# A change to a kernel

A Trainium2 kernel in raw Bass. Each change is traced through the code before it is run; then its result is given, and at the end why.

## The kernel

This version passes the check below. Parts that the changes do not touch are left out, as marked.

~~~python
from contextlib import ExitStack
import concourse.bass as bass
from concourse import mybir
F32 = mybir.dt.float32
F32R = mybir.dt.float32r
BF16 = mybir.dt.bfloat16
FP16 = mybir.dt.float16
I32 = mybir.dt.int32
U32 = mybir.dt.uint32
ALU = mybir.AluOpType
ACT = mybir.ActivationFunctionType
AX_X = mybir.AxisListType.X
P = 128
KIB = 1024
class Chain:
    def __init__(self, eng, sem):
        self.eng, self.sem, self.n = eng, sem, 0
    def __call__(self, ins):
        self.n = self.n + 1
        ins.then_inc(self.sem, 1)
        self.eng.wait_ge(self.sem, self.n)
def gps_layer(nc, x, src, dst, W1, b1, gamma, beta, W2, b2, WqT, bq, WkT, bk, WvT, bv, WoT, bo,
              rwT, w1T, fb1, w2T, fb2, out):
    T, D = x.shape
    NB = -(-T // P)
    TP = NB * P
    LAST = T - (NB - 1) * P
    KC = D // P
    H = 8
    DH = D // H
    NPAIR = H // 2
    TILES = [(c, min(512, TP - c)) for c in range(0, TP, 512)]
    KTILES = [(c, min(512, T - c)) for c in range(0, T, 512)]
    CW = T + 1
    CTILES = [(c, min(512, CW - c)) for c in range(0, CW, 512)]
    NT = len(TILES)
    E = src.shape[0]
    EP = max(p for p in range(1, P + 1) if E % p == 0)
    EC = E // EP
    SC = 4 * P
    NSC = -(-E // SC) + NB
    NSC += NSC % 2
    NCH = 4 * NSC
    NE = rwT.shape[1]
    F = w1T.shape[1]
    FC = F // P
    CAP = 512
    NG = H * NB
    EPS_K, EPS_LN = 1e-6, 1e-5
    q_dram = nc.dram_tensor("q_scratch", [2, D, TP], F32, kind="Internal").ap()
    k_dram = nc.dram_tensor("k_scratch", [2, D, TP], F32, kind="Internal").ap()
    v_dram = nc.dram_tensor("v_scratch", [P, H, NB * P], F32, kind="Internal").ap()
    e_dram = nc.dram_tensor("edge_scratch", [P * NCH, 2], I32, kind="Internal").ap()
    with ExitStack() as ctx:
        def sb(name, shape, dt):
            return ctx.enter_context(nc.sbuf_tensor(name, shape, dt))
        def sem(name):
            return ctx.enter_context(nc.semaphore(name))
        ident = sb("ident", [P, P], F32)
        ones_m = sb("ones_m", [P, P], F32)
        mask_a = sb("mask_a", [P, P], F32)
        mask_b = sb("mask_b", [P, P], F32)
        head_ones = sb("head_ones", [P, P], F32)
        before = sb("before", [P, P], F32)
        iota_f = sb("iota_f", [P, P], F32)
        iota_h = sb("iota_h", [P, TP], FP16)
        ln_mv = sb("ln_mv", [P, NB, 2], F32)
        ln_st = sb("ln_st", [P, NB, 6], F32)
        rstd = sb("rstd", [P, NB], F32)
        nt_a = sb("nt_a", [P, NB], F32)
        nt_i = sb("nt_i", [P, NB], I32)
        rowsum = sb("rowsum", [P, NG], F32)
# ... lines 73 to 75 left out
        deg = sb("deg", [P, NB], F32)
# ... lines 77 to 89 left out
        def at(name, kib, shape, dt):
            return nc.alloc_sbuf_tensor_at(name, shape, dt, offset=arena_base + int(kib * KIB))
        H1 = at("H1", 177, [P, NB, D], F32)
        VV = at("VV", 0, [P, H, NB, P], F32R)
        XT = [at("xt_hi", 40, [P, KC, TP], F32R), at("xt_lo", 60, [P, KC, TP], F32R)]
        WH = [[at(f"w{r}_{'hl'[k]}", 80 + 16 * r + 8 * k, [P, KC, D], F32R) for k in range(2)] for r in range(2)]
        WRAW = [at(f"wraw{r}", 112 + 8 * r, [P, KC, D], F32) for r in range(2)]
        X = at("X", 128, [P, NB, D], F32)
        QF = [at(f"qf{r}", 128 + 15 * r, [P, TP], F32) for r in range(2)]
        QH = [at(f"qh{r}", 133 + 15 * r, [P, TP], F32R) for r in range(2)]
        QL = [at(f"ql{r}", 138 + 15 * r, [P, TP], F32R) for r in range(2)]
# ... lines 101 to 120 left out
        QS = [at(f"qs{r}", 0 + 20 * r, [P, 2, TP], F32R) for r in range(2)]
        KS = [at(f"ks{r}", 10 + 20 * r, [P, TP], F32R) for r in range(2)]
        VS = [at(f"vs{r}", 15 + 20 * r, [P, NB, P], F32R) for r in range(2)]
        PT = [[at(f"pt{r}{'hl'[k]}", 40 + 20 * r + 10 * k, [P, NB, 2 * P], F32R) for k in range(2)] for r in range(2)]
        SN = [at(f"sn{r}", 80 + 5 * r, [P, T], F32) for r in range(2)]
        PR = [at(f"pr{r}", 90 + 5 * r, [P, TP], F32) for r in range(2)]
        OP = at("OP", 100, [P, NPAIR, TP], F32)
        OM = at("OM", 120, [P, NPAIR, TP], F32)
        ON = [at("on_hi", 40, [P, NPAIR, TP], F32R), at("on_lo", 60, [P, NPAIR, TP], F32R)]
        WO = [at("wo_hi", 0, [P, KC, D], F32R), at("wo_lo", 8, [P, KC, D], F32R)]
        WO_RAW = at("wo_raw", 140, [P, KC, D], F32)
# ... lines 132 to 134 left out
        ACC = at("ACC", 157, [P, NB, D], F32)
        CT = at("CT", 105, [P, NB, TP], F32)
        CTR = at("CTR", 105, [P, NB, TP], F32R)
        OHS = [at(f"ohs{r}", 80 + 2.5 * r, [P, TP], BF16) for r in range(8)]
        OHD = [at(f"ohd{r}", 28 + 0.25 * r, [P, P], BF16) for r in range(8)]
        e_load = at("e_load", 24, [P, NCH, 2], I32)
        e_df = at("e_df", 26, [P, NCH], F32)
        oh_dist = [at(f"oh_dist{r}", 16 + 2.5 * r, [P, TP], BF16) for r in range(2)]
        e_sf = at("e_sf", 27, [P, NCH], F32)
        HS = [at("hs_hi", 60, [P, NB, D], F32R), at("hs_lo", 80, [P, NB, D], F32R)]
        G = at("G", 16, [P, KC, TP], F32)
        roots_t = at("roots_t", 100, [1, TP], F32)
        dinv_all = at("dinv_all", 36, [P, TP], F32)
        GR = [at("gr_hi", 177, [P, KC, TP], F32R), at("gr_lo", 16, [P, KC, TP], F32R)]
# ... lines 149 to 153 left out
        XN = [at(f"xn{r}", kib, [P, D], F32) for r, kib in enumerate((36, 38, 3, 5))]
        X2T = [at("x2t_hi", 177, [P, KC, TP], F32R), at("x2t_lo", 40, [P, KC, TP], F32R)]
        RW_RAW = at("rw_raw", 0, [P, KC, NE], F32)
        RW = [at("rw_hi", 1, [P, KC, NE], F32R), at("rw_lo", 2, [P, KC, NE], F32R)]
# ... lines 158 to 162 left out
        LG = at("LG", 100, [P, NB, NE], F32)
        EL = at("EL", 102.5, [P, NB, NE], F32)
        MK = at("MK", 29, [P, NB, NE], F32)
        MR = at("MR", 31.5, [P, NB, NE], F32)
# ... lines 167 to 170 left out
        HF = at("HF", 105, [P, FC, TP], F32)
        HFH = [at("hf_hi", 115, [P, FC, TP], F32R), at("hf_lo", 125, [P, FC, TP], F32R)]
        PS = ctx.enter_context(nc.psum_tensor("PS", [P, 8, 512], F32))
# ... lines 174 to 234 left out
        xr_in = sem("xr_in")
        xr_b = sem("xr_b")
        wo_ps = sem("wo_ps")
        acc_done = sem("acc_done")
        e_ready = sem("e_ready")
        oh_dve = sem("oh_dve")
        oh_dist_done = sem("oh_dist_done")
        oh_act = sem("oh_act")
        ct_ps = sem("ct_ps")
        ct_add = sem("ct_add")
        ct_ready = [sem("ct_ready_even"), sem("ct_ready_odd")]
        dd_ready = sem("dd_ready")
        dr_ps = sem("dr_ps")
        dr_done = sem("dr_done")
        hs_hi = sem("hs_hi")
        hs_lo = sem("hs_lo")
        g_ps = sem("g_ps")
# ... lines 252 to 285 left out
        def blk(b):
            return slice(b * P, (b + 1) * P)
        PARTS = [(0, 4), (4, NB)]
        def pt_banks(b0, b1):
            return ps_flat[:, 3 * 512 + b0 * P:3 * 512 + b1 * P].rearrange("p (b t) -> p b t", b=b1 - b0)
        def row_bcast(v):
            return v.rearrange("(a n) -> a n", a=1).to_broadcast([P, v.shape[0]])
        def w_view(w):
            return w.rearrange("(c p) n -> p c n", p=P)
        @block.sync
        def _(sp):
# ... lines 297 to 316 left out
            def load_head(h, slot):
                rows = bass.ds(h * DH, DH)
                for half in range(2):
                    part = slice(half * DH, (half + 1) * DH)
                    sp.dma_start(QS[slot][part, :, :].bitcast(F32),
                                 q_dram[:, rows, :].rearrange("l d t -> d l t")).then_inc(stack_in[slot], 16)
                    sp.dma_start(KS[slot][part, :].bitcast(F32), k_dram[half, rows, :]).then_inc(stack_in[slot], 16)
                sp.dma_start(VS[slot][:, :, :].bitcast(F32).rearrange("p b d -> p (b d)"),
                             v_dram[:, bass.ds(h, 1), :].rearrange("p a n -> p (a n)")).then_inc(stack_in[slot], 16)
            sp.wait_ge(v_lo, NB)
            sp.dma_start(v_dram, VV[:, :, :, :].bitcast(F32).rearrange("p h b d -> p h (b d)")).then_inc(v_out, 16)
# ... lines 328 to 361 left out
        def _(gp):
            link = Chain(gp, pool)
            nc.gpsimd.memset(X[:, NB - 1, :], 0.0).then_inc(x_pad, 1)
            nc.gpsimd.memset(e_fill[:, :], -1).then_inc(fill_set, 1)
            nc.gpsimd.memset(ones_c[:, :], 1.0)
            nc.gpsimd.memset(ones_m[:, :], 1.0)
# ... lines 368 to 376 left out
            nc.gpsimd.affine_select(out=ident[:, :], in_=ident[:, :], compare_op=ALU.not_equal, fill=1.0,
                                    base=0, pattern=[[-1, P]], channel_multiplier=1)
            nc.gpsimd.affine_select(out=before[:, :], in_=before[:, :], compare_op=ALU.is_gt, fill=0.0,
                                    base=0, pattern=[[1, P]], channel_multiplier=-1)
            nc.gpsimd.iota(iota_f[:, :], pattern=[[1, P]], base=0, channel_multiplier=0,
                           allow_small_or_imprecise_dtypes=True)
            nc.gpsimd.iota(iota_h[:, :], pattern=[[1, TP]], base=0, channel_multiplier=0,
                           allow_small_or_imprecise_dtypes=True).then_inc(const_done, 1)
            gp.wait_ge(fill_out, 64)
            gp.wait_ge(scat_ready, 1)
            for c in range(EC):
                nc.gpsimd.indirect_dma_start(
                    out=e_dram, out_offset=bass.IndirectOffsetOnAxis(ap=pos_i[:, c:c + 1], axis=0),
                    in_=pairs[:, c, :], in_offset=None).then_inc(scat_done, 16)
            gp.wait_ge(edges_placed, 1)
            gp.wait_ge(h1_done, NB)
            gp.wait_ge(ks_ps, 1)
            gp.wait_ge(qk_out[0], 32 * NPAIR)
            gp.wait_ge(qk_out[1], 32 * NPAIR)
            nc.gpsimd.memset(ACC[:, NB - 1, :], 0.0).then_inc(x_pad, 1)
            gp.wait_ge(x_pad, 2)
            gp.dma_start(ACC[:, 0:NB - 1, :], x[0:(NB - 1) * P, :].rearrange("(b p) d -> p b d", p=P)).then_inc(xr_in, 16)
# ... lines 399 to 404 left out
            nc.gpsimd.affine_select(out=head_rows[:, :], in_=head_rows[:, :], compare_op=ALU.is_ge, fill=0.0,
                                    base=DH - 1, pattern=[[-1, D]], channel_multiplier=DH).then_inc(head_rows_done, 1)
            gp.wait_ge(xr_in, 48)
            nc.gpsimd.tensor_tensor(ACC[:, :, :], ACC[:, :, :], bo_all[:, None, :].to_broadcast([P, NB, D]),
                                    ALU.add).then_inc(xr_b, 1)
            for p in range(NPAIR - 1):
                gp.wait_ge(o_out, NB * (p + 1))
                nc.gpsimd.tensor_tensor(OP[:, p, :], OP[:, p, :], OM[:, p, :], ALU.add).then_inc(o_sum, 1)
            gp.wait_ge(wo_lo, 1)
            gp.wait_ge(xr_b, 1)
            nc.gpsimd.memset(CT[:, 7:NB, :], 0.0)
            gp.wait_ge(o_sum, NPAIR)
            nc.gpsimd.memset(CT[:, 3:7, :], 0.0)
            gp.wait_ge(on_lo, NPAIR * NT)
            link(nc.gpsimd.memset(CT[:, 0:3, :], 0.0))
            for b in range(NB):
                nc.gpsimd.tensor_copy(CT[:, b, b * P:(b + 1) * P], ident[:, :]).then_inc(ct_add, 1)
        def one(ap3):
            return ap3.rearrange("p a d -> p (a d)")
        @block.scalar
        def _(act):
            def xt_high(b):
                act.wait_ge(xt_ps, b + 1)
                nc.scalar.activation(XT[0][:, :, bass.ds(b * P, P)],
                                     PS[:, bass.ds(b % 2, 1), :].rearrange("p a (c t) -> p (a c) t", c=KC),
                                     ACT.Copy).then_inc(xt_hi, 1)
            def v_high(b):
                act.wait_ge(v_biased, b + 1)
                nc.scalar.activation(VV[:, :, bass.ds(b, 1), 0:DH].rearrange("p h a d -> p (h a) d"),
                                     vt[:, bass.ds(b % 2, 1), :].rearrange("p a (h d) -> p (a h) d", h=H),
                                     ACT.Copy).then_inc(v_hi, 1)
            xt_high(0)
            xt_high(1)
            for n in range(2):
                act.wait_ge(w_in[n], 16)
                nc.scalar.activation(WH[n][0][:, :, :], WRAW[n][:, :, :], ACT.Copy).then_inc(w_hi, 1)
            with act.Fori(0, NB - 2) as b:
                v_high(b)
# ... lines 443 to 445 left out
            for n in range(2):
                act.wait_ge(w_in[n + 2], 16)
                act.wait_ge((v_ps, h1_ps)[n], NB)
                nc.scalar.activation(WH[n][0][:, :, :], WRAW[n][:, :, :], ACT.Copy).then_inc(w_hi, 1)
            act.wait_ge(bias_in, 16 * 7)
            act.wait_ge(xn_ready, NB)
            act.wait_ge(xt_ps, NB)
            for j in range(2 * NPAIR):
# ... lines 454 to 459 left out
                for t, (c0, w) in enumerate(TILES):
# ... lines 461 to 463 left out
                    nc.scalar.activation(QH[j % 2][:, c0:c0 + w], PS[:, n % 4, 0:w], ACT.Relu,
                                         bias=bias).then_inc(qk_act, 1)
            def exp_step(p, i):
                g = p * (2 * NB) + i
                act.wait_ge(s_neg, g + 1)
                if not (first(p) and i < 2):
                    act.wait_ge(pt_ps, g * 2 - 2)
                nc.scalar.activation(PR[i % 2][:, 0:T], SN[i % 2][:, :], ACT.Exp, scale=-1.0,
                                     bias=negmax[:, i % 2:i % 2 + 1],
                                     accum_out=rowsum[:, bass.ds(g, 1)]).then_inc(p_exp, 1)
            def hi_step(p, i):
                g = p * (2 * NB) + i
                if i % 2 == 0 and not (first(p) and i < 4):
                    act.wait_ge(av_done, p * NB + i // 2 - 1)
                for part, (b0, b1) in enumerate(PARTS):
                    act.wait_ge(pt_ps, g * 2 + (part + 1))
                    nc.scalar.activation(PT[i // 2 % 2][0][:, b0:b1, (i % 2) * P:(i % 2 + 1) * P], pt_banks(b0, b1),
                                         ACT.Copy).then_inc(pt_hi, 1)
            def out_step(p, k):
                a, m = ((OP, OM) if k < NB // 2 else (OM, OP))
                cols = slice((k % (NB // 2)) * 2 * P, (k % (NB // 2) + 1) * 2 * P)
                act.wait_ge(av_done, p * NB + k + 1)
                keep, move = ((slice(0, DH), slice(DH, P)) if k < NB // 2 else (slice(DH, P), slice(0, DH)))
                nc.scalar.activation(one(OP[keep, bass.ds(p, 1), cols]), PS[keep, 6 + k % 2, 0:2 * P], ACT.Copy)
                nc.scalar.activation(one(OM[keep, bass.ds(p, 1), cols]), PS[move, 6 + k % 2, 0:2 * P],
                                     ACT.Copy).then_inc(o_out, 1)
            def first(p):
                return type(p) is int and p == 0
# ... lines 492 to 512 left out
            act.wait_ge(wo_in, 16)
            nc.scalar.activation(WO[0][:, :, :], WO_RAW[:, :, :], ACT.Copy).then_inc(wo_hi, 1)
            act.wait_ge(rt_ps, 1)
            nc.scalar.activation(sums_t[:, :], ps_flat[0:H, 3 * 512:3 * 512 + TP], ACT.Copy).then_inc(rt_done, 1)
            act.wait_ge(av_done, NG // 2)
            for t, (c0, w) in enumerate(TILES):
                for p in range(NPAIR):
                    act.wait_ge(on_f, NPAIR * t + p + 1)
                    nc.scalar.activation(ON[0][:, p, c0:c0 + w], OP[:, p, c0:c0 + w], ACT.Copy).then_inc(on_hi, 1)
            def one_hot(i, par, wait=True):
                nc.scalar.activation(oh_dist[par][:, 0:T], iota_h[:, 0:T], ACT.Abs, scale=-1.0,
                                     bias=e_sf[:, bass.ds(i * 4 + 3, 1)]).then_inc(oh_dist_done, 1)
                act.wait_ge(oh_dist_done, i + 1)
                if wait:
                    act.wait_ge(ct_ps, i - 1)
                nc.scalar.activation(OHS[4 * par + 3][:, 0:T], oh_dist[par][:, 0:T], ACT.Relu, scale=-1.0,
                                     bias=ones_m[:, 0:1]).then_inc(oh_act, 1)
            act.wait_ge(e_ready, 1)
            one_hot(0, 0, wait=False)
            one_hot(1, 1, wait=False)
            act.wait_ge(w2_in, 32)
            nc.scalar.activation(W2H[0][:, :, :], W2_RAW[:, :, :], ACT.Copy).then_inc(w2_hi, 1)
            with act.Fori(1, NSC // 2) as k:
                one_hot(k * 2, 0)
                one_hot(k * 2 + 1, 1)
            act.wait_ge(ct_add, NB + NSC)
            act.wait_ge(dd_ready, 1)
            for b in range(NB):
                if b % 2 == 0:
                    nc.scalar.activation(CTR[:, b, :], CT[:, b, :], ACT.Copy).then_inc(ct_ready[0], 1)
                nc.scalar.activation(HS[0][:, b, :], H1[:, b, :], ACT.Copy, scale=dinv[:, b:b + 1]).then_inc(hs_hi, 1)
                if b == 0:
                    act.wait_ge(rt_ps, 2)
                    nc.scalar.activation(roots_t[:, :], ps_flat[0:1, 5 * 512:5 * 512 + TP], ACT.Copy).then_inc(rt_done, 1)
                if 2 <= b < 2 + NT:
                    c0, w = TILES[b - 2]
                    act.wait_ge(dr_ps, b - 1)
                    nc.scalar.activation(dinv_all[:, c0:c0 + w], PS[:, 6 + (b - 2) % 2, 0:w], ACT.Copy).then_inc(dr_done, 1)
            act.wait_ge(hs_lo, NB)
            for c in range(KC):
                act.wait_ge(bn_done, max(c, 1))
                scale, bias = small[:, c:c + 1], small[:, KC + c:KC + c + 1]
                nc.scalar.activation(GR[0][:, c, :], G[:, c, :], ACT.Relu, scale=scale, bias=bias)
                nc.scalar.activation(G[:, c, :], G[:, c, :], ACT.Relu, scale=scale, bias=bias).then_inc(gr_relu, 1)
            act.wait_ge(g_ps, KC * NT)
            with act.Fori(0, NB) as b:
                act.wait_ge(h2_b, b + 1)
                nc.scalar.activation(one(H2[0][:, bass.ds(b, 1), :]), one(ht[:, bass.ds(b % 2, 1), :]), ACT.Copy,
                                     scale=dinv[:, bass.ds(b, 1)]).then_inc(h2_hi, 1)
            act.wait_ge(f_in, 64)
            for raw, hi in ((RW_RAW, RW[0]), (F1_RAW, F1[0]), (F2_RAW, F2[0])):
                nc.scalar.activation(hi[:, :, :], raw[:, :, :], ACT.Copy).then_inc(f_hi, 1)
            def x2t_high(b):
                act.wait_ge(x2t_ps, b + 1)
                nc.scalar.activation(X2T[0][:, :, blk(b)], PS[:, 2 + b % 2, :].rearrange("p (c t) -> p c t", c=KC),
                                     ACT.Copy).then_inc(x2t_hi, 1)
            def gelu(t, f):
                n, (c0, w) = FC * t + f, TILES[t]
                act.wait_ge(u_ps, n + 1)
                nc.scalar.activation(HF[:, f, c0:c0 + w], PS[:, (6, 7, 0)[n % 3], 0:w], ACT.Gelu,
                                     bias=fb1_sb[:, f:f + 1]).then_inc(u_gelu, 1)
                act.wait_ge(u_gelu, n + 1)
                nc.scalar.activation(HFH[0][:, f, c0:c0 + w], HF[:, f, c0:c0 + w], ACT.Copy).then_inc(u_hi, 1)
            for b in range(8):
                x2t_high(b)
# ... lines 578 to 590 left out
        def _(ve):
            V = nc.vector
            link = Chain(ve, dve)
            def rsqrt(out_t, in_t, n):
                t, ti = nt_a[:, 0:n], nt_i[:, 0:n]
                link(V.tensor_scalar(ti, in_t.bitcast(I32), 1, None, ALU.logical_shift_right))
                link(V.tensor_scalar(out_t.bitcast(I32), ti, float(-0x5F3759DF), -1.0, ALU.add, ALU.mult))
                for _ in range(3):
                    link(V.scalar_tensor_tensor(t, out_t, -0.5, out_t, ALU.mult, ALU.mult))
                    link(V.tensor_tensor(t, t, in_t, ALU.mult))
                    link(V.scalar_tensor_tensor(out_t, t, 1.5, out_t, ALU.add, ALU.mult))
# ... lines 602 to 615 left out
            def layernorm_1(b0, b1):
                layernorm(b0, b1, lambda b: X[:, b, :], lambda b: X[:, b, :], lambda b: None,
                          lambda b: ve.wait_ge(x_in[b], 16), xn_ready)
            layernorm_1(0, 2)
            layernorm_1(2, 6)
            def weight_low(n):
                ve.wait_ge(w_hi, n + 1)
                V.tensor_tensor(WH[n % 2][1][:, :, :], WRAW[n % 2][:, :, :], WH[n % 2][0][:, :, :].bitcast(F32),
                                ALU.subtract).then_inc(w_lo, 1)
            def xt_low(b):
                ve.wait_ge(xt_hi, b + 1)
                V.tensor_tensor(XT[1][:, :, bass.ds(b * P, P)],
                                PS[:, bass.ds(b % 2, 1), :].rearrange("p a (c t) -> p (a c) t", c=KC),
                                XT[0][:, :, bass.ds(b * P, P)].bitcast(F32), ALU.subtract).then_inc(xt_lo, 1)
            def v_bias(b):
                ve.wait_ge(v_ps, b + 1)
                V.tensor_tensor(one(vt[:, bass.ds(b % 2, 1), :]), one(PS[:, bass.ds(b % 2 + 2, 1), :]), bv_all[:, :],
                                ALU.add).then_inc(v_biased, 1)
            def h1_bias(b):
                ve.wait_ge(h1_ps, b + 1)
                V.tensor_tensor(one(H1[:, bass.ds(b, 1), :]), one(PS[:, bass.ds(b % 2 + 4, 1), :]), b1_all[:, :],
                                ALU.add).then_inc(h1_done, 1)
            def v_low(b):
                ve.wait_ge(v_hi, b + 1)
                V.tensor_tensor(VV[:, :, bass.ds(b, 1), DH:P].rearrange("p h a d -> p (h a) d"),
                                vt[:, bass.ds(b % 2, 1), :].rearrange("p a (h d) -> p (a h) d", h=H),
                                VV[:, :, bass.ds(b, 1), 0:DH].rearrange("p h a d -> p (h a) d").bitcast(F32),
                                ALU.subtract).then_inc(v_lo, 1)
# ... lines 644 to 652 left out
            def bucket_total(b):
                V.tensor_scalar(e_mask[:, :], e_bf[:, :], iota_f[0:EP, b:b + 1], None, ALU.is_equal, ALU.add,
                                accum_out=e_tot[0:EP, b:b + 1]).then_inc(etot_ready, 1)
# ... lines 656 to 681 left out
            def edge_offsets():
                ve.wait_ge(epre_ready, 1)
                link(V.tensor_copy(e_cnti[:, :], PS[:, 7, 64:64 + NB]))
                link(V.tensor_scalar(e_cnt[:, :], e_cnti[:, :], float(SC - 1), None, ALU.add))
                link(V.tensor_copy(e_cnti[:, :], e_cnt[:, :]))
                link(V.tensor_scalar(e_cnti[:, :], e_cnti[:, :], 9, None, ALU.logical_shift_right))
                link(V.tensor_copy(e_nsc[:, :], e_cnti[:, :]))
                link(V.tensor_tensor_scan(e_end[:, :], ones_c[:, 0:NB], e_nsc[:, :], 0.0, ALU.mult, ALU.add))
                link(V.tensor_tensor(e_base[:, :], e_end[:, :], e_nsc[:, :], ALU.subtract))
                link(V.tensor_scalar(e_base[:, :], e_base[:, :], float(SC), -1.0, ALU.mult, ALU.add))
                link(V.tensor_tensor(e_base[:, :], PS[:, 7, 0:NB], e_base[:, :], ALU.add))
                link(V.memset(e_pos[:, :], 0.0))
            def edge_bucket(b):
                link(V.tensor_scalar(e_mask[:, :], e_bf[:, :], iota_f[0:EP, b:b + 1], None, ALU.is_equal))
                link(V.tensor_tensor_scan(e_cum[:, :], ones_c[0:EP, 0:EC], e_mask[:, :], 0.0, ALU.mult, ALU.add))
                link(V.scalar_tensor_tensor(e_cum[:, :], e_cum[:, :], e_base[0:EP, b:b + 1], e_mask[:, :],
                                            ALU.add, ALU.mult))
                link(V.tensor_tensor(e_pos[:, :], e_pos[:, :], e_cum[:, :], ALU.add))
            def edge_places():
                link(V.tensor_copy(e_tmp[:, :], e_pos[:, :]))
                link(V.tensor_scalar(pos_i[:, :], e_tmp[:, :], 2, P - 1, ALU.logical_shift_right, ALU.bitwise_and))
                link(V.tensor_scalar(pos_i[:, :], pos_i[:, :], float(NCH), None, ALU.mult))
                link(V.tensor_scalar(e_bkt[:, :], e_tmp[:, :], 9, 2, ALU.logical_shift_right, ALU.logical_shift_left))
                link(V.tensor_tensor(pos_i[:, :], pos_i[:, :], e_bkt[:, :], ALU.add))
                link(V.tensor_scalar(e_tmp[:, :], e_tmp[:, :], 3, None, ALU.bitwise_and))
                link(V.tensor_tensor(pos_i[:, :], pos_i[:, :], e_tmp[:, :], ALU.add))
                link(V.tensor_scalar(pairs[:, :, 0], e_dst[:, :], P - 1, None, ALU.bitwise_and))
                V.tensor_copy(pairs[:, :, 1], e_src[:, :]).then_inc(scat_ready, 1)
            def superchunk_offsets():
                link(V.memset(e_acc[:, :], 0.0))
                for b in range(NB):
                    link(V.scalar_tensor_tensor(e_acc[:, :], iota_f[0:1, 0:NSC], e_end[0:1, b:b + 1], e_acc[:, :],
                                                ALU.is_ge, ALU.add))
                link(V.tensor_scalar(e_acc[:, :], e_acc[:, :], float(NB - 1), float(TP), ALU.min, ALU.mult))
                V.tensor_copy(bkt_row[:, :], e_acc[:, :]).then_inc(edges_placed, 1)
                ve.wait_ge(edges_placed, 1)
            EDGE_J = (NB + 1) // 2
# ... lines 719 to 737 left out
            def first(p):
                return type(p) is int and p == 0
            def neg_step(p, i):
                g = p * (2 * NB) + i
                ve.wait_ge(s_ready, g + 1)
                if not (first(p) and i < 2):
                    ve.wait_ge(p_exp, g - 1)
                V.tensor_scalar(SN[i % 2][:, :], ps_flat[:, 0:T], negr[:, bass.ds(g, 1)], None, ALU.mult, ALU.min,
                                accum_out=negmax[:, i % 2:i % 2 + 1]).then_inc(s_neg, 1)
            def lo_step(p, i):
                g = p * (2 * NB) + i
                q = slice((i % 2) * P, (i % 2 + 1) * P)
                for part, (b0, b1) in enumerate(PARTS):
                    ve.wait_ge(pt_hi, g * 2 + (part + 1))
                    V.tensor_tensor(PT[i // 2 % 2][1][:, b0:b1, q], pt_banks(b0, b1),
                                    PT[i // 2 % 2][0][:, b0:b1, q].bitcast(F32), ALU.subtract).then_inc(pt_lo, 1)
            def att_steps(p):
                for i in range(2 * NB):
                    neg_step(p, i)
                    if i > 0:
                        lo_step(p, i - 1)
                    elif not first(p):
                        lo_step(p - 1, 2 * NB - 1)
# ... lines 761 to 772 left out
            def normalise(t, p):
                n, (c0, w) = NPAIR * t + p, TILES[t]
                ve.wait_ge(r_ps, n + 1)
                V.tensor_tensor(OP[:, p, c0:c0 + w], PS[:, n % 3, 0:w], OP[:, p, c0:c0 + w], ALU.mult).then_inc(on_f, 1)
            def normal_low(t, p):
                n, (c0, w) = NPAIR * t + p, TILES[t]
                ve.wait_ge(on_hi, n + 1)
                V.tensor_tensor(ON[1][:, p, c0:c0 + w], OP[:, p, c0:c0 + w], ON[0][:, p, c0:c0 + w].bitcast(F32),
                                ALU.subtract).then_inc(on_lo, 1)
            steps = [(t, p) for t in range(NT) for p in range(NPAIR)]
            for n, (t, p) in enumerate(steps):
                normalise(t, p)
                if n == 1:
                    ve.wait_ge(wo_hi, 1)
                    V.tensor_tensor(WO[1][:, :, :], WO_RAW[:, :, :], WO[0][:, :, :].bitcast(F32),
                                    ALU.subtract).then_inc(wo_lo, 1)
                if n > 0:
                    normal_low(*steps[n - 1])
            normal_low(*steps[-1])
            ve.wait_ge(edges_back, 16)
            V.tensor_copy(e_df[:, :], e_load[:, :, 0])
            V.tensor_copy(e_sf[:, :], e_load[:, :, 1]).then_inc(e_ready, 1)
            ve.wait_ge(e_ready, 1)
            ve.wait_ge(r_ps, NPAIR * NT)
            for oh in OHS:
                V.memset(oh[:, T:CW], 1.0)
            ct_flat = CT[:, :, :].rearrange("p b t -> p (b t)")
            def one_hots(i, par, wait=True):
                if wait:
                    ve.wait_ge(ct_ps, i - 1)
                for j in range(4):
                    col = bass.ds(i * 4 + j, 1)
                    if j < 3:
                        V.tensor_scalar(OHS[4 * par + j][:, 0:T], iota_h[:, 0:T], e_sf[:, col], None, ALU.is_equal)
                    V.tensor_scalar(OHD[4 * par + j][:, :], iota_h[:, 0:P], e_df[:, col], None,
                                    ALU.is_equal).then_inc(oh_dve, 1)
            def add_counts(i, par):
                off = ve.value_load(bkt_row[0:1, bass.ds(i, 1)], min_val=0, max_val=(NB - 1) * TP)
                ve.wait_ge(ct_ps, i + 1)
                ve.wait_ge(ct_add, i + NB)
                V.tensor_tensor(ct_flat[:, bass.ds(off, CW)], ps_flat[:, par * 2048:par * 2048 + CW],
                                ct_flat[:, bass.ds(off, CW)], ALU.add).then_inc(ct_add, 1)
            one_hots(0, 0, wait=False)
            one_hots(1, 1, wait=False)
            ve.wait_ge(xr_b, 1)
            with ve.Fori(0, NB) as b:
                ve.wait_ge(wo_ps, b + 1)
                V.tensor_tensor(one(ACC[:, bass.ds(b, 1), :]), one(PS[:, bass.ds(b % 4 + 4, 1), :]),
                                one(ACC[:, bass.ds(b, 1), :]), ALU.add).then_inc(acc_done, 1)
            ve.wait_ge(ct_add, NB)
            add_counts(0, 0)
            one_hots(2, 0)
# ... lines 825 to 828 left out
                one_hots(k * 2 + 2, 0)
                add_counts(k * 2 + 1, 1)
            one_hots(NSC - 1, 1)
            add_counts(NSC - 2, 0)
            add_counts(NSC - 1, 1)
            ve.wait_ge(ct_add, NB + NSC)
            link(V.tensor_scalar(deg[:, :], CT[:, :, T], 1.0, None, ALU.add))
            rsqrt(dinv[:, :], deg[:, :], NB)
            V.tensor_copy(deg[:, :], dinv[:, :]).then_inc(dd_ready, 1)
            for b in range(NB):
                if b % 2 == 1:
                    V.tensor_copy(CTR[:, b, :], CT[:, b, :]).then_inc(ct_ready[1], 1)
                ve.wait_ge(hs_hi, b + 1)
                V.scalar_tensor_tensor(HS[1][:, b, :], H1[:, b, :], dinv[:, b:b + 1], HS[0][:, b, :].bitcast(F32),
                                       ALU.mult, ALU.subtract).then_inc(hs_lo, 1)
            ve.wait_ge(w2_hi, 1)
            V.tensor_tensor(W2H[1][:, :, :], W2_RAW[:, :, :], W2H[0][:, :, :].bitcast(F32), ALU.subtract).then_inc(w2_lo, 1)
            ve.wait_ge(dr_done, NT)
            def channel_stats(c):
                for t, (c0, w) in enumerate(TILES):
                    n = NT * c + t
                    ve.wait_ge(g_ps, n + 1)
                    V.tensor_tensor(G[:, c, c0:c0 + w], PS[:, n % 8, 0:w], dinv_all[:, c0:c0 + w],
                                    ALU.mult).then_inc(g_done, 1)
                ve.wait_ge(g_done, NT * (c + 1))
                for t, (c0, w) in enumerate(KTILES):
                    last = V.bn_stats(ln_st[:, t, :], G[:, c, c0:c0 + w])
                link(last)
                link(V.bn_aggr(ln_mv[:, c, :], ln_st[:, 0:NT, :]))
            def batch_norm(c0, c1):
                c, cb = slice(c0, c1), slice(KC + c0, KC + c1)
                link(V.tensor_scalar(var_c[:, c], ln_mv[:, c, 1], EPS_LN, None, ALU.add))
                rsqrt(rstd[:, c], var_c[:, c], c1 - c0)
                link(V.tensor_tensor(small[:, c], gamma_sb[:, c], rstd[:, c], ALU.mult))
                link(V.tensor_tensor(small[:, cb], ln_mv[:, c, 0], small[:, c], ALU.mult))
                V.tensor_tensor(small[:, cb], beta_sb[:, c], small[:, cb], ALU.subtract).then_inc(bn_done, 1)
            def relu_low(c):
                ve.wait_ge(gr_relu, c + 1)
                V.tensor_tensor(GR[1][:, c, :], G[:, c, :], GR[0][:, c, :].bitcast(F32), ALU.subtract).then_inc(gr_lo, 1)
            channel_stats(0)
            channel_stats(1)
# ... lines 870 to 878 left out
            def h2_bias(b):
                ve.wait_ge(h2_ps, b + 1)
                V.tensor_tensor(one(ht[:, bass.ds(b % 2, 1), :]), one(PS[:, bass.ds((b + 4) % 8, 1), :]), b2_all[:, :],
                                ALU.add).then_inc(h2_b, 1)
            def h2_low(b):
                ve.wait_ge(h2_hi, b + 1)
                V.scalar_tensor_tensor(one(H2[1][:, bass.ds(b, 1), :]), one(ht[:, bass.ds(b % 2, 1), :]),
                                       dinv[:, bass.ds(b, 1)], one(H2[0][:, bass.ds(b, 1), :]).bitcast(F32),
                                       ALU.mult, ALU.subtract).then_inc(h2_lo, 1)
            h2_bias(0)
            h2_bias(1)
# ... lines 890 to 898 left out
            def x2_add(b):
                ve.wait_ge(a2_ps, b + 1)
                V.scalar_tensor_tensor(ACC[:, b, :], PS[:, (6, 7, 0, 1)[b % 4], :], dinv[:, b:b + 1], ACC[:, b, :],
                                       ALU.mult, ALU.add).then_inc(x2_done, 1)
            def x2t_low(b):
                ve.wait_ge(x2t_hi, b + 1)
                V.tensor_tensor(X2T[1][:, :, blk(b)], PS[:, 2 + b % 2, :].rearrange("p (c t) -> p c t", c=KC),
                                X2T[0][:, :, blk(b)].bitcast(F32), ALU.subtract).then_inc(x2t_lo, 1)
            def layernorm_2(b0, b1):
                layernorm(b0, b1, lambda b: ACC[:, b, :], lambda b: XN[b % 4][:, :],
                          lambda b: ve.wait_ge(x2t_ps, b - 3) if b >= 4 else None,
                          lambda b: ve.wait_ge(x2_done, b + 1), xn2_ready)
            def hidden_low(t):
                c0, w = TILES[t]
                for f in range(FC):
                    ve.wait_ge(u_hi, FC * t + f + 1)
                    V.tensor_tensor(HFH[1][:, f, c0:c0 + w], HF[:, f, c0:c0 + w], HFH[0][:, f, c0:c0 + w].bitcast(F32),
                                    ALU.subtract).then_inc(u_lo, 1)
# ... lines 917 to 977 left out
        def _(pe):
            MM = nc.tensor.matmul
            def product(out_t, pairs_t):
                steps = [(a[i], b[j]) for a, b in pairs_t for i, j in ((0, 0), (0, 1), (1, 0))]
                for s, (l, r) in enumerate(steps):
                    last = MM(out_t, l, r, start=s == 0, stop=s == len(steps) - 1)
                return last
            pe.wait_ge(const_done, 1)
            def transpose_x(b):
                pe.wait_ge(xn_ready, b + 1)
                if b >= 2:
                    pe.wait_ge(xt_lo, b - 1)
                for c in range(KC):
                    last = nc.tensor.transpose(PS[:, b % 2, c * P:(c + 1) * P], X[:, b, c * P:(c + 1) * P], ident[:, :])
                last.then_inc(xt_ps, 1)
# ... lines 993 to 1011 left out
            def key_sums(j):
                pe.wait_ge(qk_act, NT * (j + 1))
                for b in range(NB):
                    g = 2 * NB * (j - NPAIR) + b
                    last = MM(PS[:, 6, g:g + NB + 1:NB], QF[j % 2][:, blk(b)], head_ones[:, DH - 1:DH + 1],
                              start=True, stop=True)
                if j == 2 * NPAIR - 1:
                    last.then_inc(ks_ps, 1)
                else:
                    last.then_inc(ks_read, 1)
# ... lines 1022 to 1035 left out
            def first(p):
                return type(p) is int and p == 0
            def scores(p, i):
                s = i // NB
                if i % NB == 0:
                    pe.wait_ge(stack_in[s], (p + 1) * 80)
                if not (first(p) and i == 0):
                    pe.wait_ge(s_neg, p * (2 * NB) + i)
                for part in range(2):
                    for t, (c0, w) in enumerate(KTILES):
                        last = MM(PS[:, t, 0:w], QS[s][:, part, blk(i % NB)], KS[s][:, c0:c0 + w],
                                  start=part == 0, stop=part == 1)
                last.then_inc(s_ready, 1)
            def transposes(p, i):
                g = p * (2 * NB) + i
                pe.wait_ge(p_exp, g + 1)
                for part, (b0, b1) in enumerate(PARTS):
                    if not (first(p) and i == 0):
                        pe.wait_ge(pt_lo, g * 2 - (1 - part))
                    for b in range(b0, b1):
                        last = nc.tensor.transpose(PS[:, 3 + b // 4, b % 4 * P:(b % 4 + 1) * P], PR[i % 2][:, blk(b)],
                                                   ident[:, :])
                    last.then_inc(pt_ps, 1)
            def values(p, k, half):
                if half == 0:
                    pe.wait_ge(pt_lo, p * (4 * NB) + 4 * (k + 1))
                    if not (first(p) and k < 2):
                        pe.wait_ge(o_out, p * NB + k - 1)
                for b in range(half * NB // 2, (half + 1) * NB // 2):
                    for part in range(2):
                        last = MM(PS[:, 6 + k % 2, 0:2 * P], VS[k // (NB // 2)][:, b, :], PT[k % 2][part][:, b, :],
                                  start=b == 0 and part == 0, stop=b == NB - 1 and part == 1)
                if half == 1:
                    last.then_inc(av_done, 1)
            def att_steps(p):
                for i in range(2 * NB):
                    scores(p, i)
                    if i > 0:
                        transposes(p, i - 1)
                    elif not first(p):
                        transposes(p - 1, 2 * NB - 1)
                    k, half = ((i - 3) // 2, 0) if i % 2 else ((i - 4) // 2, 1)
                    if k >= 0:
                        values(p, k, half)
                    elif not first(p):
                        values(p - 1, k + NB, half)
# ... lines 1082 to 1094 left out
            def spread_sums(t):
                c0, w = TILES[t]
                for p in range(NPAIR):
                    n = NPAIR * t + p
                    if n >= 3:
                        pe.wait_ge(on_f, n - 2)
                    MM(PS[:, n % 3, 0:w], head_rows[0:H, blk(p)], sums_t[:, c0:c0 + w], start=True, stop=True).then_inc(r_ps, 1)
            def project(t):
                pe.wait_ge(on_lo, NPAIR * (t + 1))
                for b in range(TILES[t][0] // P, (TILES[t][0] + TILES[t][1]) // P):
                    if b >= 4:
                        pe.wait_ge(acc_done, b - 3)
                    product(PS[:, 4 + b % 4, :], [([ON[l][:, c, blk(b)] for l in range(2)],
                                                   [WO[l][:, c, :] for l in range(2)]) for c in range(KC)]).then_inc(wo_ps, 1)
# ... lines 1109 to 1116 left out
            project(1)
            project(2)
            def counts(i, par, wait=True):
                if wait:
                    pe.wait_ge(ct_add, i + NB - 1)
                for j in range(4):
                    if j < 3:
                        pe.wait_ge(oh_dve, i * 4 + (j + 1))
                    else:
                        pe.wait_ge(oh_dve, i * 4 + 4)
                        pe.wait_ge(oh_act, i + 1)
                    for t, (c0, w) in enumerate(CTILES):
                        last = MM(PS[:, 4 * par + t, 0:w], OHD[4 * par + j][:, :], OHS[4 * par + j][:, c0:c0 + w],
                                  start=j == 0, stop=j == 3)
                last.then_inc(ct_ps, 1)
            pe.wait_ge(acc_done, NB)
            pe.wait_ge(on_f, NPAIR * NT)
            with pe.Fori(0, NSC // 2) as k:
                counts(k * 2, 0)
                counts(k * 2 + 1, 1)
            pe.wait_ge(ct_add, NB + NSC)
            pe.wait_ge(dd_ready, 1)
            for b in range(NB):
# ... lines 1140 to 1142 left out
            def spread_roots(t):
                c0, w = TILES[t]
                MM(PS[:, 6 + t % 2, 0:w], ones_m[0:1, :], roots_t[:, c0:c0 + w], start=True, stop=True).then_inc(dr_ps, 1)
            def agg1(n, b):
                c, (c0, w) = n // NT, TILES[n % NT]
                for l in range(2):
                    last = MM(PS[:, n % 8, 0:w], HS[l][:, b, c * P:(c + 1) * P], CTR[:, b, c0:c0 + w],
                              start=b == 0 and l == 0, stop=b == NB - 1 and l == 1)
                if b == NB - 1:
                    last.then_inc(g_ps, 1)
            for b in range(NB):
                pe.wait_ge(ct_ready[b % 2], b // 2 + 1)
                pe.wait_ge(hs_lo, b + 1)
                for n in range(2 * NT):
                    agg1(n, b)
                if b == 0:
                    spread_roots(0)
                    spread_roots(1)
# ... lines 1161 to 1169 left out
            def h2_part(b, c):
                for k, (i, j) in enumerate(((0, 0), (0, 1), (1, 0))):
                    last = MM(PS[:, (b + 4) % 8, :], GR[i][:, c, blk(b)], W2H[j][:, c, :],
                              start=c == 0 and k == 0, stop=c == KC - 1 and k == 2)
                if c == KC - 1:
                    last.then_inc(h2_ps, 1)
# ... lines 1176 to 1188 left out
            def agg2(b):
                if b < 4:
                    pe.wait_ge(h2_b, (3, 4, 5, 6)[b])
                else:
                    pe.wait_ge(x2_done, b - 3)
                for d in range(NB):
                    if b == 0:
                        pe.wait_ge(h2_lo, d + 1)
                    for l in range(2):
                        last = MM(PS[:, A2_BANKS[b % 4], :], CTR[:, d, blk(b)], H2[l][:, d, :],
                                  start=d == 0 and l == 0, stop=d == NB - 1 and l == 1)
                last.then_inc(a2_ps, 1)
            def transpose_x2(b):
                pe.wait_ge(xn2_ready, b + 1)
                if b >= 2:
                    pe.wait_ge(x2t_lo, b - 1)
                for c in range(KC):
                    last = nc.tensor.transpose(PS[:, 2 + b % 2, c * P:(c + 1) * P], XN[b % 4][:, c * P:(c + 1) * P],
                                               ident[:, :])
                last.then_inc(x2t_ps, 1)
            def logits(b):
                pe.wait_ge(x2t_lo, b + 1)
                if b == 0:
                    pe.wait_ge(f_lo, 3)
                product(PS[:, 4 + b // 8, b % 8 * NE:(b % 8 + 1) * NE],
                        [([X2T[l][:, c, blk(b)] for l in range(2)], [RW[l][:, c, :] for l in range(2)])
                         for c in range(KC)]).then_inc(lg_ps, 1)
            U_BANKS = (6, 7, 0)
            def hidden(t, f):
                n, (c0, w) = FC * t + f, TILES[t]
                pe.wait_ge(x2t_lo, (c0 + w) // P)
                if n >= 3:
                    pe.wait_ge(u_gelu, n - 2)
                else:
                    pe.wait_ge(x2_done, NB)
                product(PS[:, U_BANKS[n % 3], 0:w], [([F1[l][:, c, blk(f)] for l in range(2)],
                                                      [X2T[l][:, c, c0:c0 + w] for l in range(2)])
                                                     for c in range(KC)]).then_inc(u_ps, 1)
            def ffn_out(b):
                if b >= 3:
                    pe.wait_ge(y_done, b - 2)
                pe.wait_ge(u_lo, FC * (b // 4 + 1))
                product(PS[:, 1 + b % 3, :], [([HFH[l][:, f, blk(b)] for l in range(2)], [F2[l][:, f, :] for l in range(2)])
                                              for f in range(FC)]).then_inc(y_ps, 1)
# ... lines 1233 to 1273 left out
_TRANSPOSED = {'L0_mix_Wq', 'L0_mix_Wk', 'L0_mix_Wv', 'L0_mix_Wo', 'L0_ffn_router_w', 'L0_ffn_w1', 'L0_ffn_w2'}
_INS = ['x', 'src', 'dst', 'L0_gnn_W1', 'L0_gnn_b1', 'L0_gnn_gamma', 'L0_gnn_beta', 'L0_gnn_W2', 'L0_gnn_b2',
        'L0_mix_Wq', 'L0_mix_bq', 'L0_mix_Wk', 'L0_mix_bk', 'L0_mix_Wv', 'L0_mix_bv', 'L0_mix_Wo', 'L0_mix_bo',
        'L0_ffn_router_w', 'L0_ffn_w1', 'L0_ffn_b1', 'L0_ffn_w2', 'L0_ffn_b2']
def kernel(**inputs):
# ... lines 1279 to 1284 left out
    for name in _INS:
# ... lines 1286 to 1288 left out
        args.append(nc.dram_tensor(f"in_{name}_dram", a.shape, _mybir.dt.from_np(a.dtype), kind="ExternalInput").ap())
    x = inputs['x']
    out = nc.dram_tensor("out_0_dram", x.shape, _mybir.dt.float32, kind="ExternalOutput").ap()
# ... lines 1292 to 1295 left out
~~~

## The check

Each version is built for the chip and then run in the instruction-level simulator with its race detector on. The run must end, and the outputs must be finite and agree with the reference within bounds. A version can fail by a data race, a semaphore race, a deadlock, NaN or inf, wrong values, a read of memory that it has not written, or a refusal by the build. The simulator fills memory that was never written with NaN and refuses most reads of bytes that still belong to an earlier tile. The race detector takes semaphore waits and drains, with what follows from them, as order. Queue order serves between TensorE's matmuls and transposes, except in the row-tile case below; on another engine it does not order a compute instruction's write after an earlier compute instruction's read, whatever the distance. It also counts as data races, when nothing orders them, two engines on one PSUM bank and 32-partition quadrant, reads included; two matmuls from different row tiles of one tiling mode into one bank and quadrant; and two Pool instructions in which different Q7 cores both read or both write the same 16 partitions, the cores being counted from each operand's start partition. A wait on an engine's compute instruction covers its earlier compute instructions. Most reads of SBUF or PSUM bytes last written under another tensor's name are refused, padding included.

## Change 1, to the kernel above

~~~diff
--- before.py
+++ after.py
@@ -63,7 +63,8 @@
         head_ones = sb("head_ones", [P, P], F32)
         before = sb("before", [P, P], F32)
         iota_f = sb("iota_f", [P, P], F32)
-        iota_h = sb("iota_h", [P, TP], FP16)
+        iota_d = sb("iota_d", [P, P], FP16)
+        iota_s = sb("iota_s", [P, TP], FP16)
         ln_mv = sb("ln_mv", [P, NB, 2], F32)
         ln_st = sb("ln_st", [P, NB, 6], F32)
         rstd = sb("rstd", [P, NB], F32)
@@ -139,7 +140,7 @@
         OHD = [at(f"ohd{r}", 28 + 0.25 * r, [P, P], BF16) for r in range(8)]
         e_load = at("e_load", 24, [P, NCH, 2], I32)
         e_df = at("e_df", 26, [P, NCH], F32)
-        oh_dist = [at(f"oh_dist{r}", 16 + 2.5 * r, [P, TP], BF16) for r in range(2)]
+        e_half = at("e_half", 16, [P, NCH], F32)
         e_sf = at("e_sf", 27, [P, NCH], F32)
         HS = [at("hs_hi", 60, [P, NB, D], F32R), at("hs_lo", 80, [P, NB, D], F32R)]
         G = at("G", 16, [P, KC, TP], F32)
@@ -238,11 +239,11 @@
         acc_done = sem("acc_done")
         e_ready = sem("e_ready")
         oh_dve = sem("oh_dve")
-        oh_dist_done = sem("oh_dist_done")
         oh_act = sem("oh_act")
         ct_ps = sem("ct_ps")
         ct_add = sem("ct_add")
-        ct_ready = [sem("ct_ready_even"), sem("ct_ready_odd")]
+        ct_ready = sem("ct_ready")
+        deg_done = sem("deg_done")
         dd_ready = sem("dd_ready")
         dr_ps = sem("dr_ps")
         dr_done = sem("dr_done")
@@ -380,7 +381,9 @@
                                     base=0, pattern=[[1, P]], channel_multiplier=-1)
             nc.gpsimd.iota(iota_f[:, :], pattern=[[1, P]], base=0, channel_multiplier=0,
                            allow_small_or_imprecise_dtypes=True)
-            nc.gpsimd.iota(iota_h[:, :], pattern=[[1, TP]], base=0, channel_multiplier=0,
+            nc.gpsimd.iota(iota_d[:, :], pattern=[[1, P]], base=0, channel_multiplier=0,
+                           allow_small_or_imprecise_dtypes=True)
+            nc.gpsimd.iota(iota_s[:, :], pattern=[[1, TP]], base=-1, channel_multiplier=0,
                            allow_small_or_imprecise_dtypes=True).then_inc(const_done, 1)
             gp.wait_ge(fill_out, 64)
             gp.wait_ge(scat_ready, 1)
@@ -412,13 +415,14 @@
                 nc.gpsimd.tensor_tensor(OP[:, p, :], OP[:, p, :], OM[:, p, :], ALU.add).then_inc(o_sum, 1)
             gp.wait_ge(wo_lo, 1)
             gp.wait_ge(xr_b, 1)
-            nc.gpsimd.memset(CT[:, 7:NB, :], 0.0)
+            nc.gpsimd.memset(CT[:, 7:NB, :], 1.0)
             gp.wait_ge(o_sum, NPAIR)
-            nc.gpsimd.memset(CT[:, 3:7, :], 0.0)
+            nc.gpsimd.memset(CT[:, 3:7, :], 1.0)
             gp.wait_ge(on_lo, NPAIR * NT)
-            link(nc.gpsimd.memset(CT[:, 0:3, :], 0.0))
+            link(nc.gpsimd.memset(CT[:, 0:3, :], 1.0))
             for b in range(NB):
-                nc.gpsimd.tensor_copy(CT[:, b, b * P:(b + 1) * P], ident[:, :]).then_inc(ct_add, 1)
+                nc.gpsimd.affine_select(out=CT[:, b, 0:CW], in_=CT[:, b, 0:CW], compare_op=ALU.is_ge, fill=0.0,
+                                        base=-1 - b * P, pattern=[[1, CW]], channel_multiplier=-1).then_inc(ct_add, 1)
         def one(ap3):
             return ap3.rearrange("p a d -> p (a d)")
         @block.scalar
@@ -519,27 +523,23 @@
                 for p in range(NPAIR):
                     act.wait_ge(on_f, NPAIR * t + p + 1)
                     nc.scalar.activation(ON[0][:, p, c0:c0 + w], OP[:, p, c0:c0 + w], ACT.Copy).then_inc(on_hi, 1)
-            def one_hot(i, par, wait=True):
-                nc.scalar.activation(oh_dist[par][:, 0:T], iota_h[:, 0:T], ACT.Abs, scale=-1.0,
-                                     bias=e_sf[:, bass.ds(i * 4 + 3, 1)]).then_inc(oh_dist_done, 1)
-                act.wait_ge(oh_dist_done, i + 1)
+            def steps_up(i, par, wait=True):
                 if wait:
                     act.wait_ge(ct_ps, i - 1)
-                nc.scalar.activation(OHS[4 * par + 3][:, 0:T], oh_dist[par][:, 0:T], ACT.Relu, scale=-1.0,
-                                     bias=ones_m[:, 0:1]).then_inc(oh_act, 1)
+                for j in (2, 3):
+                    nc.scalar.activation(OHS[4 * par + j][:, 0:CW], iota_s[:, 0:CW], ACT.Sign,
+                                         bias=e_half[:, bass.ds(i * 4 + j, 1)]).then_inc(oh_act, 1)
             act.wait_ge(e_ready, 1)
-            one_hot(0, 0, wait=False)
-            one_hot(1, 1, wait=False)
+            steps_up(0, 0, wait=False)
+            steps_up(1, 1, wait=False)
             act.wait_ge(w2_in, 32)
             nc.scalar.activation(W2H[0][:, :, :], W2_RAW[:, :, :], ACT.Copy).then_inc(w2_hi, 1)
             with act.Fori(1, NSC // 2) as k:
-                one_hot(k * 2, 0)
-                one_hot(k * 2 + 1, 1)
+                steps_up(k * 2, 0)
+                steps_up(k * 2 + 1, 1)
             act.wait_ge(ct_add, NB + NSC)
             act.wait_ge(dd_ready, 1)
             for b in range(NB):
-                if b % 2 == 0:
-                    nc.scalar.activation(CTR[:, b, :], CT[:, b, :], ACT.Copy).then_inc(ct_ready[0], 1)
                 nc.scalar.activation(HS[0][:, b, :], H1[:, b, :], ACT.Copy, scale=dinv[:, b:b + 1]).then_inc(hs_hi, 1)
                 if b == 0:
                     act.wait_ge(rt_ps, 2)
@@ -791,21 +791,20 @@
             normal_low(*steps[-1])
             ve.wait_ge(edges_back, 16)
             V.tensor_copy(e_df[:, :], e_load[:, :, 0])
-            V.tensor_copy(e_sf[:, :], e_load[:, :, 1]).then_inc(e_ready, 1)
+            link(V.tensor_copy(e_sf[:, :], e_load[:, :, 1]))
+            V.tensor_scalar(e_half[:, :], e_sf[:, :], -1.0, 0.5, ALU.mult, ALU.add).then_inc(e_ready, 1)
             ve.wait_ge(e_ready, 1)
             ve.wait_ge(r_ps, NPAIR * NT)
-            for oh in OHS:
-                V.memset(oh[:, T:CW], 1.0)
             ct_flat = CT[:, :, :].rearrange("p b t -> p (b t)")
             def one_hots(i, par, wait=True):
                 if wait:
                     ve.wait_ge(ct_ps, i - 1)
                 for j in range(4):
                     col = bass.ds(i * 4 + j, 1)
-                    if j < 3:
-                        V.tensor_scalar(OHS[4 * par + j][:, 0:T], iota_h[:, 0:T], e_sf[:, col], None, ALU.is_equal)
-                    V.tensor_scalar(OHD[4 * par + j][:, :], iota_h[:, 0:P], e_df[:, col], None,
-                                    ALU.is_equal).then_inc(oh_dve, 1)
+                    if j < 2:
+                        V.tensor_scalar(OHS[4 * par + j][:, 0:CW], iota_s[:, 0:CW], e_sf[:, col], None, ALU.is_ge)
+                    V.tensor_scalar(OHD[4 * par + j][:, :], iota_d[:, :], e_df[:, col], 1.0 if j < 2 else 0.5,
+                                    ALU.is_equal, ALU.mult).then_inc(oh_dve, 1)
             def add_counts(i, par):
                 off = ve.value_load(bkt_row[0:1, bass.ds(i, 1)], min_val=0, max_val=(NB - 1) * TP)
                 ve.wait_ge(ct_ps, i + 1)
@@ -832,12 +831,14 @@
             add_counts(NSC - 2, 0)
             add_counts(NSC - 1, 1)
             ve.wait_ge(ct_add, NB + NSC)
-            link(V.tensor_scalar(deg[:, :], CT[:, :, T], 1.0, None, ALU.add))
+            link(V.tensor_tensor(deg[:, :], CT[:, :, T], CT[:, :, 0], ALU.subtract))
+            V.tensor_scalar(deg[:, :], deg[:, :], 1.0, None, ALU.max).then_inc(deg_done, 1)
+            ve.wait_ge(deg_done, 1)
             rsqrt(dinv[:, :], deg[:, :], NB)
             V.tensor_copy(deg[:, :], dinv[:, :]).then_inc(dd_ready, 1)
+            link(V.tensor_scalar(CTR[:, :, TP - 1], CT[:, :, TP - 1], 0.0, None, ALU.mult))
             for b in range(NB):
-                if b % 2 == 1:
-                    V.tensor_copy(CTR[:, b, :], CT[:, b, :]).then_inc(ct_ready[1], 1)
+                V.tensor_tensor(CTR[:, b, 0:TP - 1], CT[:, b, 1:TP], CT[:, b, 0:TP - 1], ALU.subtract).then_inc(ct_ready, 1)
                 ve.wait_ge(hs_hi, b + 1)
                 V.scalar_tensor_tensor(HS[1][:, b, :], H1[:, b, :], dinv[:, b:b + 1], HS[0][:, b, :].bitcast(F32),
                                        ALU.mult, ALU.subtract).then_inc(hs_lo, 1)
@@ -1120,11 +1121,9 @@
                 if wait:
                     pe.wait_ge(ct_add, i + NB - 1)
                 for j in range(4):
-                    if j < 3:
-                        pe.wait_ge(oh_dve, i * 4 + (j + 1))
-                    else:
-                        pe.wait_ge(oh_dve, i * 4 + 4)
-                        pe.wait_ge(oh_act, i + 1)
+                    pe.wait_ge(oh_dve, i * 4 + (j + 1))
+                    if j >= 2:
+                        pe.wait_ge(oh_act, i * 2 + (j - 1))
                     for t, (c0, w) in enumerate(CTILES):
                         last = MM(PS[:, 4 * par + t, 0:w], OHD[4 * par + j][:, :], OHS[4 * par + j][:, c0:c0 + w],
                                   start=j == 0, stop=j == 3)
@@ -1151,7 +1150,7 @@
                 if b == NB - 1:
                     last.then_inc(g_ps, 1)
             for b in range(NB):
-                pe.wait_ge(ct_ready[b % 2], b // 2 + 1)
+                pe.wait_ge(ct_ready, b + 1)
                 pe.wait_ge(hs_lo, b + 1)
                 for n in range(2 * NT):
                     agg1(n, b)
~~~

### Trace

1. The diff, in order.
 - `iota_h` [P, TP] FP16 becomes `iota_d` [P, P] and `iota_s` [P, TP], both FP16. This adds 256 bytes per partition.
 - `oh_dist` goes. `e_half` [P, NCH] F32 appears at arena 16 KiB.
 - Semaphores: `oh_dist_done` goes, `ct_ready` becomes a single one, and `deg_done` is new.
 - Pool: two iotas, the second with base -1. The CT memsets fill 1.0, and `affine_select` on `CT[:, b, 0:CW]` replaces the identity copy.
 - Scalar: `one_hot` becomes `steps_up`, which writes OHS j = 2, 3 with Sign. The CTR copy is removed.
 - Vector: `e_half` is made, the OHS memset is removed, OHS j = 0, 1 use `is_ge`, and OHD is scaled by 1.0 or 0.5. `deg` becomes a difference. Column TP-1 of CTR is zeroed, then CTR is a difference of CT columns.
 - Tensor: new `oh_act` thresholds and the single `ct_ready` wait.

2. Sizes. A [P, TP] F32 tile takes 5 KiB (`QF` at 128 and `QH` at 133), so TP = 1280, NB = 10 and NT = 3. The old memset `oh[:, T:CW]` on a [P, TP] tile means CW = T+1 <= 1280. FP16 holds the integers -1..1278 exactly. `e_load` is [P, NCH, 2] I32 between 24 and 26 KiB, so NCH <= 256 and `e_half` takes at most 1 KiB, 16 to 17.

3. Is the step algebra right? `iota_s[t] = t-1`. For j < 2, OHS is 1 when t-1 >= src, a step up at t = src+1. For j >= 2, Sign takes t-1-src+0.5, which is never 0 and gives -1 or +1. With OHD 0.5 this contributes -0.5 or +0.5. In both cases CT[t+1]-CT[t] rises by 1 exactly at t = src. Filler edges carry -1, so OHD is all zero against `iota_d` and they add nothing.

4. Initial CT. `affine_select` keeps 1.0 where t-1-128b-p >= 0, else writes 0. For b = 0, p = 0 the kept columns start at 1, so the difference at 0 is 1, the self loop. For b = 9 and node >= T, every column 0..T is 0, so valid columns have difference 0. Columns CW..TP-1 keep 1.0, giving finite values in padding columns only. The Pool order is held by `link(nc.gpsimd.memset(CT[:, 0:3, :], 1.0))`, a wait that covers the earlier memsets. Each select then works in place on its own block, and `ct_add` reaches 10.

5. Degree. `CT[:, :, T] - CT[:, :, 0]`: a valid row gives edges + 1, since column 0 holds 0 or the -0.5 terms and column T holds 1 or +0.5. A padding row gives 0, and the max makes it 1. The first op is linked, and the second is followed by `ve.wait_ge(deg_done, 1)`. The result matches the old count + 1.

6. Does the scalar half race with earlier users of 80..100 KiB? Scalar now also writes OHS[2] and OHS[6]. Before that it waits for `on_f` up to 12, and each `on_f` follows Vector's `ve.wait_ge(r_ps, n + 1)`. Attention's Tensor reads of PR precede those matmuls on the Tensor queue. For i = 0 and 1 these are first uses. For i = 2 the wait is ct_ps >= 1, after which OHS parity 0 has been read. That closes.

7. Counts on `oh_act`. Scalar adds two per i. Tensor waits i*2+1 at j = 2 and i*2+2 at j = 3. For i = 0: 1 and 2. For i = 5: 11 and 12. For i = NSC-1: 2*NSC-1 and 2*NSC, the total. `oh_dve` gives 4 per i, each increment after the OHS write of its j < 2. The Tensor side never asks for more than is posted.

8. `e_half`: written by Vector after `link` on `e_sf`, read by Scalar after `e_ready`. The bytes 16..17 KiB belonged to VS[0] (15..20). Its last Tensor reads are behind `act.wait_ge(av_done, NG // 2)`, then `on_hi`, which Vector waited for in `normal_low`. The next printed users are G and gr_lo at 16. G is written on `g_ps`, which comes after `ct_add` reached NB+NSC and hence after all uses of `e_half` by way of OHS. Lines 101 to 120 of the layout are left out; no finding rests on them.

9. `ct_ready`: Vector posts one per b, then waits `hs_hi` b+1, which Scalar posts without waiting on `ct_ready`. Scalar at b = 0 waits `rt_ps` 2, whose producer is in left-out lines near Tensor's `dd_ready` wait, before `agg1`. In the printed lines no cycle is formed. Tensor waits b+1 for b = 0..9, ten in all.

10. The CTR difference. `CT = at("CT", 105, ..., F32)` and `CTR = at("CTR", 105, ..., F32R)` are two tensors on the same bytes. Is the shifted in-place write sound? Output t is written from inputs t+1 and t. Element t+1 is still unwritten when it is needed, and fp32 `tensor_tensor` runs at 1x per the Trainium skill (VectorE: DVE Perf Modes), so no second port writes a later half early. The shift itself is sound.

11. Who last wrote each byte read? Before the loop:
 `link(V.tensor_scalar(CTR[:, :, TP - 1], CT[:, :, TP - 1], 0.0, None, ALU.mult))`
 This writes column 1279 of all ten blocks under the name CTR. At b = 0 the next instruction is
 `V.tensor_tensor(CTR[:, b, 0:TP - 1], CT[:, b, 1:TP], CT[:, b, 0:TP - 1], ALU.subtract)`.
 Its first input covers columns 1..1279 under the name CT. Column 1279 of block 0 was last written as CTR, and nothing rewrites it as CT. The check refuses most reads of bytes last written under another tensor's name, padding included. In the old code each `CT[:, b, :]` was read once, by the copy that wrote `CTR[:, b, :]`, and never afterwards. Here the link completes the write first, so the refused read occurs on every schedule.

12. Numeric effect of the same read: CTR[1278] becomes 0 - CT[1278]. That is a padding column unless T = 1279, so the values alone would probably survive.

13. Weighing. Counts, step algebra, degree and reuse of OHS close. The new operands (Sign with a [P, 1] bias, F32 `affine_select` on SBUF, `tensor_scalar` with one pointer and one immediate) break no rule in the printed text, and 256 bytes of growth is small. The certain fault is the read through CT of column TP-1 after its write through CTR, at the first CTR difference. The forecast is a refused read of another tensor's bytes.

Verdict before the run: it reads memory that it has not written, or goes out of bounds (chance of passing: 8 in 100).

### Result

The version read memory that it had not written, or went out of bounds.

~~~text
RuntimeError: Attempt to read data for sbuf tensor CT_111 (id: 99) accessed memory that's potentially conflicting with
  - CTR_112 (line 92, 
~~~

## Trying a fix

Step 11 found this fault. `CT_111` (id 99) is the tensor being read. `CTR_112` (line 92, where the message is cut) is the name that wrote column `TP - 1` too early. That column has to be zeroed after each block's last read through `CT`.

~~~diff
--- before.py
+++ after.py
@@ -837,7 +837,7 @@
             rsqrt(dinv[:, :], deg[:, :], NB)
             V.tensor_copy(deg[:, :], dinv[:, :]).then_inc(dd_ready, 1)
-            link(V.tensor_scalar(CTR[:, :, TP - 1], CT[:, :, TP - 1], 0.0, None, ALU.mult))
             for b in range(NB):
-                V.tensor_tensor(CTR[:, b, 0:TP - 1], CT[:, b, 1:TP], CT[:, b, 0:TP - 1], ALU.subtract).then_inc(ct_ready, 1)
+                link(V.tensor_tensor(CTR[:, b, 0:TP - 1], CT[:, b, 1:TP], CT[:, b, 0:TP - 1], ALU.subtract))
+                V.tensor_scalar(CTR[:, b, TP - 1:TP], ones_m[:, 0:1], 0.0, None, ALU.mult).then_inc(ct_ready, 1)
                 ve.wait_ge(hs_hi, b + 1)
                 V.scalar_tensor_tensor(HS[1][:, b, :], H1[:, b, :], dinv[:, b:b + 1], HS[0][:, b, :].bitcast(F32),
~~~

Each block is now read through `CT` once, wholly before its last column becomes `CTR`, and the zero comes from `ones_m`. The link orders that write after the read. `ct_ready` still rises once per block and covers both writes. The link adds ten counts to `dve`, matched by its own waits. The remaining risk is a fault hidden behind this one, such as the shifted in-place subtraction or the `Sign` steps; passing looks likelier than not. Chance of passing: 77 in 100.

The patched version passed the check.

The run confirms that the order of read and edge write was the fault, and that the shifted subtraction and the `Sign` steps behind it pass; the patched version was not run on a chip. The patch cures the fault. "read through `CT` once" holds only within the loop: `add_counts` and the degree line read it too.

## Why change 1 failed

The check refuses most reads of bytes last written under another tensor's name, padding included. Before the change, all reads of a block through `CT`, the copy's included, came no later than its first `CTR` write.

On a chip the names mean nothing; the early zero would give column 1278 the value 0 - CT[1278] (not run). That column is padding when T < 1279 and real when T = 1279. T is not printed, so harm there stays open.

The trace in hindsight. The forecast was right, and step 11 decided it. One phrase there is false: "each `CT[:, b, :]` was read once, by the copy". `add_counts` reads `ct_flat` and the degree line reads `CT[:, :, T]` as well; both come before any `CTR` write. The patched version keeps the in-place shift of step 10, so the simulator accepts it; that settles nothing about the chip. It also keeps the step algebra, the degree and the semaphore counts of steps 3 to 9, apart from the added link, and the check accepts them. Step 9 rested partly on left-out lines for the `rt_ps` producer.

To carry over. When two tensor names share bytes, check for each byte, edge columns included, that no read under the old name comes after a write under the new name, unless the byte has been written again under the old name in between.
